# A change to a kernel

A Trainium2 kernel in raw Bass. Each change is traced through the code before it is run; then its result is given, and at the end why.

## The inputs

From the reference program:

~~~python
kernel_name = 'mk_flamingo_gated_d1_seqx_r4_d8d570'
~~~

The reference program's inputs, by name, type and shape:

~~~text
x: float32 [32, 256, 256]
ctx_1024: float32 [32, 77, 256]
mask_BxS2_if0: int32 [32, 77]
g_xattn: float32 [1]
g_ffn: float32 [1]
L0_xattn_W: float32 [256, 256]
L0_xattn_b: float32 [256]
L0_ffn_w_in: float32 [1024, 256]
L0_ffn_w_out: float32 [256, 512]
L0_ffn_w1: float32 [1024, 256]
L0_ffn_w2: float32 [8, 256, 512]
L0_ffn_wg: float32 [2, 256]
L0_ffn_we: float32 [8, 256]
L0_ffn_gb: float32 [2]
L0_ffn_eb: float32 [8]
~~~

## The kernel

This version passes the check below. Parts that the changes do not touch are left out, as marked.

~~~python
from contextlib import ExitStack
import concourse.bass as bass
from concourse import mybir
F = mybir.dt.float32
R = mybir.dt.float32r
BF = mybir.dt.bfloat16
I32 = mybir.dt.int32
ALU = mybir.AluOpType
ACT = mybir.ActivationFunctionType
AX = mybir.AxisListType.X
P = 128
NB, S, D, K = 32, 256, 256, 77
H, DH = 16, 16
G = 2
KR = 100
HID = 512
NE = 8
EPS = 1e-5
NEG = -1e30
# ... lines 20 to 25 stand in the diff
        self.count = {}
        self.lists = {e: [] for e in ("pe", "act", "dve", "pool", "sp")}
    def op(self, eng, fn, *waits, mark=True):
        ev = None
        if mark:
            self.count[eng] = self.count.get(eng, 0) + 1
            ev = (eng, self.count[eng])
        self.lists[eng].append((waits, fn, eng if mark else None, 1))
        return ev
    def dma(self, eng, sem, fn, *waits):
        self.count[sem] = self.count.get(sem, 0) + 16
        self.lists[eng].append((waits, fn, sem, 16))
        return (sem, self.count[sem])
    def emit(self, eng, e):
        seen = {}
        for waits, fn, sem, inc in self.lists[eng]:
# ... lines 42 to 49 left out
            if sem is not None:
# ... lines 51 to 54 left out
class Banks:
    def __init__(self, tensors):
        self.t = tensors
        self.free = [[] for _ in tensors]
        self.n = 0
    def take(self):
        i = self.n % len(self.t)
        self.n += 1
        waits = self.free[i]
        self.free[i] = []
        return self.t[i], i, waits
    def release(self, i, *evs):
        self.free[i] = list(evs)
def build(nc, A, out):
    ctx = ExitStack()
# ... lines 70 to 79 stand in the diff
        banks = [ctx.enter_context(nc.psum_tensor(f"bank{i}", [P, 512], F)) for i in range(8)]
        PA = Banks(banks[0:5])
        PF = Banks(banks[5:8])
        def sbs(c):
            def sb(name, shape, dt=F):
                return c.enter_context(nc.sbuf_tensor(name, shape, dt))
# ... lines 86 to 95 stand in the diff
        caus = sb("caus", [P, K])
        cauT = sb("cauT", [K, K], BF)
        mhalf = sb("mhalf", [P, 2])
        mkT = sb("mkT", [K, NB], I32)
        pbias = sb("pbias", [K, NB])
        brow = sb("brow", [P, D])
        lbias = sb("lbias", [10, 1])
        winh = sb("winh", [P, 2, 1024], R)
        winl = sb("winl", [P, 2, 1024], R)
        woh = sb("woh", [P, 4, D], R)
        wol = sb("wol", [P, 4, D], R)
        wth = sb("wth", [P, 2, D], R)
        wtl = sb("wtl", [P, 2, D], R)
        wgf = sb("wgf", [P, 2, 10])
# ... lines 110 to 124 stand in the diff
        mv = sb("mv", [P, 2, 2, 2])
# ... lines 126 to 144 stand in the diff
        x2l = sb("x2l", [P, 2, 2, 512], R)
        tt = sb("tt", [P, 512])
        gf = sb("gf", [P, 2, 512])
        gh = sb("gh", [P, 4, 512], R)
# ... lines 149 to 154 stand in the diff
            return pooled[0]
        c_id0 = pool(lambda e: e.memset(ident[:, :], 0.0))
        c_cz = pool(lambda e: e.memset(caus[:, :], 0.0))
        c_id = pool(lambda e: e.affine_select(out=ident[:, :], in_=ident[:, :], compare_op=ALU.not_equal,
                    fill=1.0, base=0, pattern=[[-1, P]], channel_multiplier=1), c_id0)
        c_ca = pool(lambda e: e.affine_select(out=caus[:, :], in_=caus[:, :], compare_op=ALU.is_ge,
                    fill=NEG, base=0, pattern=[[-1, K]], channel_multiplier=1), c_cz)
        c_idb = q.op("dve", lambda e: e.tensor_copy(identb[:, :], ident[:, :]), c_id)
        c_cat = pool(lambda e: e.memset(cauT[:, :], 0.0))
# ... lines 164 to 169 stand in the diff
        c_bd = pool(lambda e: e.affine_select(out=bd[:, :], in_=bd[:, :], compare_op=ALU.is_ge, fill=0.0,
                    base=15, pattern=[[16, 8]], channel_multiplier=-1), c_bd)
        c_ks0 = q.op("dve", lambda e: e.memset(Kst[0:96, :, :, :, :].bitcast(F), 0.0))
        c_ks1 = pool(lambda e: e.memset(Kst[96:KR, :, :, :, :].bitcast(F), 1.0))
        kp = Kst[96:KR, :, :, :, :].rearrange("r s g (p j) k -> r (s g p) j k", j=2)
        for j, rows in ((0, (1, 3)), (1, (0, 2))):
            for r in rows:
# ... lines 177 to 182 stand in the diff
        c_wg1 = q.op("dve", lambda e: e.memset(wgl[:, :, :].bitcast(F), 0.0))
        d_c = q.dma("sp", "cst", lambda e: e.dma_start(mkT[:, :], A["maskT"]))
        d_c = q.dma("sp", "cst", lambda e: e.dma_start(brow[:, :], A["L0_xattn_b"].partition_broadcast(P)))
        d_c = q.dma("sp", "cst", lambda e: e.dma_start(gx[:, 0:1], A["g_xattn"].partition_broadcast(P)))
        d_c = q.dma("sp", "cst", lambda e: e.dma_start(gx[:, 1:2], A["g_ffn"].partition_broadcast(P)))
        d_c = q.dma("sp", "cst", lambda e: e.dma_start(lbias[0:2, :], A["L0_ffn_gb"].rearrange("(n a) -> n a", a=1)))
# ... lines 189 to 194 stand in the diff
        d_w1 = q.dma("sp", "w1", lambda e: e.dma_start(
            stage[:, 2048:3072].rearrange("p (c n) -> p c n", c=4), A["woutT"].rearrange("(c p) n -> p c n", p=P)))
        d_w2 = q.dma("sp", "w2", lambda e: e.dma_start(
            stage[:, 3072:3584].rearrange("p (c n) -> p c n", c=2), A["WT"].rearrange("(c p) n -> p c n", p=P)))
        def split(src, hi, lo, *w):
            a = q.op("act", lambda e: e.activation(hi, src, ACT.Copy), *w)
            return q.op("dve", lambda e: e.tensor_tensor(lo, src, hi.bitcast(F), ALU.subtract), a, *w), a
        c_tg = q.op("act", lambda e: e.activation(tg[:, 0:2], gx[:, :], ACT.Tanh), d_c)
        c_tgh = q.op("dve", lambda e: e.tensor_scalar(tg[:, 2:3], tg[:, 1:2], 0.5, None, ALU.mult), c_tg)
        c_b = q.op("dve", lambda e: e.tensor_scalar(brow[:, :], brow[:, :], tg[:, 0:1], None, ALU.mult), c_tg, d_c)
        c_pb = q.op("dve", lambda e: e.tensor_scalar(pbias[:, :], mkT[:, :], 1.0, NEGP, ALU.is_equal, ALU.mult), d_c)
        w_g, _ = split(wgf[:, :, :], wgh[:, :, 0:10], wgl[:, :, 0:10], d_c, c_wg0, c_wg1)
        w_t, _ = split(stage[:, 3072:3584].rearrange("p (c n) -> p c n", c=2), wth[:, :, :], wtl[:, :, :], d_w2)
        w_in, _ = split(stage[:, 0:2048].rearrange("p (c n) -> p c n", c=2), winh[:, :, :], winl[:, :, :], d_w0)
        w_out, _ = split(stage[:, 2048:3072].rearrange("p (c n) -> p c n", c=4), woh[:, :, :], wol[:, :, :], d_w1)
        Pt_free = [w_out]
        E = {}
        def old(name, n, *k):
            return E[(name, n, *k)] if n >= 0 else None
# ... lines 214 to 279 left out
        def transposed(src, dh, dl, w, wdst):
            bk, i, free = PA.take()
            v = bk[:, :].rearrange("p (c t) -> p c t", c=2)
            for t in range(2):
                for c in range(2):
                    last = t == 1 and c == 1
# ... lines 286 to 292 left out
        def s1(b):
            s = b % 2
            src = xt[:, b % 2, :, :]
            n = norm(src, xn[:, :, :], 0, [E["x", b]], [old("xnT", b - 1)])
            E["xn", b] = n
            yield
            h, l, m = transposed(xn[:, :, :], xTh[:, s, :, :], xTl[:, s, :, :], [n],
                                 [old("xw", b - 2), old("mm", b - 2)])
            E["xnT", b] = m
            E["xTh", b] = h
            for k, t in ((0, xTh), (1, xTl)):
                d = q.dma("sp", f"xw{s}", lambda e, k=k, t=t: e.dma_start(
                    xd[s, k].rearrange("(c p) t -> p c t", p=P), t[:, s, :, :].bitcast(F)), h, l, old("xs", b - 2))
# ... lines 306 to 315 stand in the diff
        def s2(b):
            s, gi, g = b % 2, b // G, b % G
            ks = gi % 2
            for r, k in enumerate((0, 0, 1)):
                d = q.dma("sp", f"xs{s}", lambda e, r=r, k=k: e.dma_start(
                    Xs[32 * r:32 * r + 32, s, :, :].bitcast(F), xd[s, k].rearrange("(m r) t -> r m t", r=32)),
                    E["xw", b], old("sT", b - 2))
            E["xs", b] = d
            for t in range(2):
                for f in range(4):
                    bk, i, free = PA.take()
# ... lines 327 to 342 left out
            hi = q.op("dve", lambda e: e.tensor_copy(mcat[:, s, :, 0:2, :], v), n, old("mT", b - 2))
            lo = q.op("dve", lambda e: e.tensor_tensor(mcat[:, s, :, 2:4, :], v, mcat[:, s, :, 0:2, :].bitcast(F),
# ... lines 345 to 450 left out
        def ffn1(c):
# ... lines 452 to 454 left out
            for fc in range(4):
# ... lines 456 to 473 left out
                f_ = q.op("dve", lambda e, bb=bb, g2=g2: e.tensor_tensor(gf[:, g2, :], tt[:, :], bb[:, :], ALU.mult),
# ... lines 475 to 478 left out
                h_ = q.op("act", lambda e, fc=fc, g2=g2: e.activation(gh[:, fc, :], gf[:, g2, :], ACT.Copy), f_,
                          old("so", c - 1))
                l_ = pool(lambda e, fc=fc, g2=g2: e.tensor_tensor(
# ... lines 482 to 486 left out
            bk, i, free = PF.take()
            n = 0
            for cc in range(2):
# ... lines 490 to 494 left out
                if cc == 0:
                    yield
            E["lgm", c] = m
            a = q.op("act", lambda e, bk=bk: e.activation(lgT[:, :], bk[0:10, :], ACT.Identity, bias=lbias[:, 0:1]), m, d_c,
                     old("lgt", c - 1))
            PF.release(i, a)
            yield
            bk, i, free = PF.take()
            for t in range(4):
                m = q.op("pe", lambda e, t=t, bk=bk: e.transpose(
# ... lines 505 to 511 stand in the diff
            for hb in range(2):
                b = 2 * c + hb
                bk, i, free = PF.take()
                v = bk[:, :].rearrange("p (t n) -> p t n", t=2)
                for t in range(2):
                    o = hb * S + t * P
                    n = 0
                    for fc in range(4):
                        for x, w in ((gh, woh), (gh, wol), (gl, woh)):
                            m = q.op("pe", lambda e, t=t, fc=fc, x=x, w=w, n=n, o=o, v=v: e.matmul(
                                v[:, t, :], x[:, fc, o:o + P], w[:, fc, :], start=n == 0, stop=n == 11),
                                w_out, *parts[fc], *free, mark=t == 1 and n == 11)
                            n += 1
                        if fc == 1 or (fc == 3 and t == 0):
# ... lines 526 to 538 stand in the diff
            gens = [(f(i - n), at) for n, f, at in SLOTS if 0 <= i - n < NB]
            if i % 2 == 0 and i < NB:
                gens.append((kv(i // 2), (0, 2, 4, 6, 8)))
            for slot in range(10):
                for g_, at in gens:
                    if slot in at:
                        next(g_)
                while done[0] < PIECES * (10 * (i - 5) + slot - LATE) // 20:
                    next(behind, None)
                    done[0] += 1
            for g_, at in gens:
                assert next(g_, "end") == "end"
            if i % 2 == 1 and i < NB - 1:
                kv_load(i // 2 + 1)
# ... lines 553 to 563 stand in the diff
        for _ in shared:
            pass
        end1 = [(n, v) for n, v in q.count.items()]
        ph1.close()
        ph2 = ExitStack()
# ... lines 569 to 736 stand in the diff
        def _(e):
            q.emit("sp", e)
        @block.scalar
        def _(e):
            q.emit("act", e)
        @block.vector
        def _(e):
            q.emit("dve", e)
        @block.gpsimd
        def _(e):
            q.emit("pool", e)
        @block.tensor
        def _(e):
            q.emit("pe", e)
def kernel(**inputs):
# ... lines 752 to 754 left out
    from concourse.bass_utils import run_bass_kernel_spmd as _run
    a = {k: _np.asarray(v) for k, v in inputs.items()}
    arrays = {k: a[k] for k in ("x", "ctx_1024", "mask_BxS2_if0", "g_xattn", "g_ffn", "L0_xattn_b", "L0_ffn_gb",
                                "L0_ffn_eb")}
    arrays["maskT"] = a["mask_BxS2_if0"].T
    arrays["ctxT"] = a["ctx_1024"].transpose(0, 2, 1)
    arrays["WT"] = a["L0_xattn_W"].T
    arrays["winT"] = a["L0_ffn_w_in"].T
    arrays["woutT"] = a["L0_ffn_w_out"].T
    arrays["w1T"] = a["L0_ffn_w1"].T
# ... lines 765 to 770 stand in the diff
        v = _np.ascontiguousarray(v)
        ins[f"in_{n}"] = v
        aps[n] = nc.dram_tensor(f"in_{n}", v.shape, _mybir.dt.from_np(v.dtype), kind="ExternalInput").ap()
    o = nc.dram_tensor("out_0", (NB, S, D), _mybir.dt.float32, kind="ExternalOutput").ap()
    build(nc, aps, o)
    r = _run(nc, [ins], core_ids=[0])
    return r.results[0]["out_0"]
~~~

## The check

Each version is built for the chip and then run in the instruction-level simulator with its race detector on. The run must end, and the outputs must be finite and agree with the reference within bounds. A version can fail by a data race, a semaphore race, a deadlock, NaN or inf, wrong values, a read of memory that it has not written, or a refusal by the build. The simulator fills memory that was never written with NaN and refuses most reads of bytes that still belong to an earlier tile.

## Change 1, to the kernel above

~~~diff
--- before.py
+++ after.py
@@ -20,6 +20,10 @@
 NEGP = -3e38
 PIECES = 27
 LATE = 1
+NT = NB * S
+NC = 12
+NTILE = 76
+NPAD = 96
 class Queues:
     def __init__(self, sems):
         self.sems = sems
@@ -70,10 +74,11 @@
     with ctx:
         names = ["pe", "act", "dve", "pool", "w0", "w1", "w2", "w3", "cst", "gl", "wst", "mk0", "mk1", "kf0", "kf1", "vf0", "vf1",
                  "kd0", "kd1", "x0", "x1", "x2", "xs0", "xs1", "mt0", "mt1", "xw0", "xw1", "mw0", "mw1", "kw0", "kw1", "xr0", "xr1", "xr2", "xr3", "xr4", "yn0", "yn1", "yr0", "yr1",
-                 "ly0", "ly1", "o0", "o1", "wa", "wb"]
+                 "ly0", "ly1", "ly2", "o0", "o1", "wa", "wb", "pre", "sc", "rc"]
         sems = {n: ctx.enter_context(nc.semaphore("s_" + n)) for n in names}
         q = Queues(sems)
-        y = nc.dram_tensor("y_dram", (NB * S, 2 * D), F, kind="Internal").ap()
+        y = nc.dram_tensor("y_dram", (NT + 1, 2 * D), F, kind="Internal").ap()
+        tab = nc.dram_tensor("tab_dram", (NC * NT + NPAD * P, 4), F, kind="Internal").ap()
         xd = nc.dram_tensor("xd_dram", (2, 2, D, S), F, kind="Internal").ap()
         md = nc.dram_tensor("md_dram", (2, 32, S), F, kind="Internal").ap()
         kdr = nc.dram_tensor("kd_dram", (2, 2, G, D, K), F, kind="Internal").ap()
@@ -86,10 +91,22 @@
             return sb
         sb = sbs(ctx)
         ident = sb("ident", [P, P])
-        LG = sb("LG", [P, 64, 10])
+        w2a = sb("w2a", [P, NE * 4 * 2 * D], R)
+        Pt = sb("Pt", [P, H, S])
+        onesb = sb("onesb", [P, P], BF)
+        Cc = sb("Cc", [P, 9, NC], BF)
         gx = sb("gx", [P, 2])
         tg = sb("tg", [P, 3])
-        ones8 = sb("ones8", [P, 2])
+        used = [0]
+        def carve(rows, shape):
+            n = 1
+            for k in shape:
+                n *= k
+            v = w2a[0:rows, used[0]:used[0] + n]
+            used[0] += n
+            names = "abcd"[0:len(shape)]
+            return v.rearrange("p (" + " ".join(names) + ") -> p " + " ".join(names),
+                               **{names[i]: shape[i] for i in range(len(shape))})
         ph1 = ExitStack()
         sb = sbs(ph1)
         identb = sb("identb", [P, P], BF)
@@ -110,15 +127,14 @@
         wgh = sb("wgh", [P, 2, P], R)
         wgl = sb("wgl", [P, 2, P], R)
         mk = sb("mk", [P, 2, G, K], I32)
-        rmf = sb("rmf", [P, K])
         rmb = sb("rmb", [P, 2, 2, K], BF)
         kf = sb("kf", [P, 2 * G, K])
         khi = sb("khi", [P, 2 * G, K], R)
         klo = sb("klo", [P, 2 * G, K], R)
         vf = sb("vf", [K, G, D])
         Vau = sb("Vau", [K, 2, G, H, 32])
-        Kst = sb("Kst", [KR, 2, G, H, K], R)
-        Kbd = sb("Kbd", [P, 2, G, H, K], R)
+        Kst = carve(KR, [2, G, H, K])
+        Kbd = carve(P, [2, G, H, K])
         xt = sb("xt", [P, 2, 2, D])
         bd = sb("bd", [P, 8])
         st = sb("st", [P, 2, 2, 6])
@@ -126,19 +142,18 @@
         ve = sb("ve", [P, 2, 2])
         rs = sb("rs", [P, 2, 2])
         xn = sb("xn", [P, 2, D])
-        xTh = sb("xTh", [P, 2, 2, S], R)
+        xTh = carve(P, [2, 2, S])
         xTl = sb("xTl", [P, 2, 2, S], R)
-        Xs = sb("Xs", [KR, 2, 8, S], R)
+        Xs = carve(KR, [2, 8, S])
         mx = sb("mx", [P, 2, 2, H])
         mneg = sb("mneg", [P, 2, 2, H])
         mcat = sb("mcat", [P, 2, 2, 4, 8], R)
         mT = sb("mT", [32, 2, S], R)
-        Pt = sb("Pt", [P, H, S])
         OT = sb("OT", [P, 4, S])
         rden = sb("rden", [P, 2, H])
         att = sb("att", [P, 2, H, DH])
-        aTh = sb("aTh", [P, 2, S], R)
-        aTl = sb("aTl", [P, 2, S], R)
+        aTh = carve(P, [2, S])
+        aTl = carve(P, [2, S])
         x1 = sb("x1", [P, 5, 2, D])
         xn2 = sb("xn2", [P, 2, D])
         x2h = sb("x2h", [P, 2, 2, 512], R)
@@ -149,6 +164,18 @@
         gl = sb("gl", [P, 4, 512], R)
         res = sb("res", [P, 2, 2, D])
         lgT = sb("lgT", [10, 512])
+        LG = sb("LG", [P, 4, 4, 10])
+        upb = sb("upb", [P, P], BF)
+        io12 = sb("io12", [P, NC])
+        l4 = sb("l4", [P, 8, 4])
+        ge4 = sb("ge4", [P, 8, 4])
+        s4t = sb("s4t", [P, 8, 4])
+        c6 = sb("c6", [P, 8, 6])
+        R1 = sb("R1", [P, 8, 8])
+        OH = sb("OH", [P, 8, NC], BF)
+        OHR = sb("OHR", [P, 8, NC])
+        rec = sb("rec", [P, 8, 4])
+        slot = sb("slot", [P, 8], I32)
         pooled = [None]
         def pool(fn, *waits):
             pooled[0] = q.op("pool", fn, pooled[0], *waits)
@@ -164,6 +191,9 @@
         c_cat = pool(lambda e: e.affine_select(out=cauT[:, :], in_=cauT[:, :], compare_op=ALU.is_ge,
                      fill=NEGP, base=0, pattern=[[1, K]], channel_multiplier=-1), c_cat)
         c_mh = pool(lambda e: e.memset(mhalf[:, :], -0.5))
+        c_up = pool(lambda e: e.memset(upb[:, :], 1.0))
+        c_up = pool(lambda e: e.affine_select(out=upb[:, :], in_=upb[:, :], compare_op=ALU.is_ge, fill=0.0,
+                    base=-1, pattern=[[1, P]], channel_multiplier=-1), c_up)
         c_bd = pool(lambda e: e.memset(bd[:, :], 1.0))
         c_bd = pool(lambda e: e.affine_select(out=bd[:, :], in_=bd[:, :], compare_op=ALU.is_ge, fill=0.0,
                     base=0, pattern=[[-16, 8]], channel_multiplier=1), c_bd)
@@ -177,6 +207,13 @@
                 c_ks1 = pool(lambda e, j=j, r=r: e.affine_select(
                     out=kp[:, :, j, :], in_=kp[:, :, j, :].bitcast(F), compare_op=ALU.not_equal, fill=0.0,
                     base=-r, pattern=[[0, 2 * G * 8], [0, K]], channel_multiplier=1), c_ks1)
+        c_on = q.op("dve", lambda e: e.memset(onesb[:, :], 1.0))
+        c_on = q.op("dve", lambda e: e.memset(Cc[:, 0, :], 0.0))
+        c_rc = q.op("dve", lambda e: e.memset(rec[:, :, :], 0.0))
+        pre = OHR[:, :, :].rearrange("p a c -> p (a c)")
+        c_pr = q.op("dve", lambda e: e.memset(pre, 0.0))
+        c_pr = q.op("dve", lambda e: e.memset(pre.rearrange("p (n c) -> p n c", c=4)[:, :, 0:1].bitcast(I32), NT), c_pr)
+        c_zr = q.op("dve", lambda e: e.memset(res[0:1, 0, :, :], 0.0))
         c_va = q.op("dve", lambda e: e.memset(Vau[:, :, :, :, :], 0.0))
         c_va1 = q.op("dve", lambda e: e.memset(Vau[:, :, :, :, 16:17], 1.0), c_va)
         c_wg0 = q.op("dve", lambda e: e.memset(wgh[:, :, :].bitcast(F), 0.0))
@@ -189,6 +226,7 @@
         d_c = q.dma("sp", "cst", lambda e: e.dma_start(lbias[2:10, :], A["L0_ffn_eb"].rearrange("(n a) -> n a", a=1)))
         d_c = q.dma("sp", "cst", lambda e: e.dma_start(wgf[:, :, 0:2], A["wgT"].rearrange("(c p) n -> p c n", p=P)))
         d_c = q.dma("sp", "cst", lambda e: e.dma_start(wgf[:, :, 2:10], A["weT"].rearrange("(c p) n -> p c n", p=P)))
+        d_c = q.dma("sp", "cst", lambda e: e.dma_start(io12[:, :], A["io12"].partition_broadcast(P)))
         stage = Pt[:, :, :].rearrange("p h s -> p (h s)")
         d_w0 = q.dma("sp", "w0", lambda e: e.dma_start(
             stage[:, 0:2048].rearrange("p (c n) -> p c n", c=2), A["winT"].rearrange("(c p) n -> p c n", p=P)))
@@ -306,10 +344,9 @@
             E["xw", b] = d
             gi, g = b // G, b % G
             ks = gi % 2
-            pm = q.op("dve", lambda e: e.tensor_scalar(rmf[:, :], mk[:, ks, g, :], 1.0, NEG, ALU.is_equal, ALU.mult),
-                      E["mk", gi], old("rm", b - 1))
-            a = q.op("dve", lambda e: e.tensor_copy(rmb[:, s, 1, :], rmf[:, :]), pm, old("mm", b - 2))
-            a = q.op("dve", lambda e: e.tensor_tensor(rmb[:, s, 0, :], rmf[:, :], caus[:, :], ALU.add), pm, c_ca,
+            a = q.op("dve", lambda e: e.tensor_scalar(rmb[:, s, 1, :], mk[:, ks, g, :], 1.0, NEG, ALU.is_equal,
+                                                      ALU.mult), E["mk", gi], old("mm", b - 2))
+            a = q.op("dve", lambda e: e.tensor_tensor(rmb[:, s, 0, :], rmb[:, s, 1, :], caus[:, :], ALU.add), a, c_ca,
                      old("mm", b - 2))
             E["rm", b] = a
             yield
@@ -505,7 +542,7 @@
                     bk[:, 16 * t:16 * t + 10], lgT[:, t * P:(t + 1) * P], ident[0:10, 0:10]), a, *free, mark=t == 3)
             E["lgt", c] = m
             cp = q.op("dve", lambda e, bk=bk: e.tensor_copy(
-                LG[:, 4 * c:4 * c + 4, :], bk[:, 0:64].rearrange("p (t n) -> p t n", t=4)[:, :, 0:10]), m)
+                LG[:, c % 4, :, :], bk[:, 0:64].rearrange("p (t n) -> p t n", t=4)[:, :, 0:10]), m, last_route[0])
             E["LG", c] = cp
             PF.release(i, cp)
             yield
@@ -526,13 +563,107 @@
                             yield
                 r = q.op("dve", lambda e, hb=hb, b=b, v=v: e.scalar_tensor_tensor(
                     res[:, hb, :, :], v, tg[:, 2:3], x1[:, b % 5, :, :], ALU.mult, ALU.add), m, E["x1", b],
-                    old("yr", b - 2))
+                    old("yr", b - 2), d_z)
                 E["res", b] = r
                 PF.release(i, r)
                 E["yr", b] = q.dma("sp", f"yr{hb}", lambda e, hb=hb, b=b: e.dma_start(
                     y[b * S:(b + 1) * S, D:2 * D].rearrange("(t p) d -> p t d", p=P), res[:, hb, :, :]), r)
                 yield
             E["so", c] = m
+        last_route = [None]
+        ranked = []
+        def route(t0, J):
+            lg = LG[:, :, :, :].rearrange("p c t n -> p (c t) n")[:, t0 % 16:t0 % 16 + J, :]
+            chain = [last_route[0]]
+            def v(fn, *w):
+                chain[0] = q.op("dve", fn, chain[0], *w)
+                return chain[0]
+            def r(i):
+                return R1[:, i, 0:J]
+            def four(x):
+                return x.unsqueeze(2).broadcast_to([P, J, 4])
+            l4_, e4, s4_, c_ = l4[:, 0:J, :], ge4[:, 0:J, :], s4t[:, 0:J, :], c6[:, 0:J, :]
+            v(lambda e: e.tensor_tensor(r(0), lg[:, :, 1], lg[:, :, 0], ALU.is_gt), E["LG", (t0 + J - 1) // 4], d_z)
+            v(lambda e: e.tensor_tensor(r(1), lg[:, :, 1], lg[:, :, 0], ALU.subtract))
+            v(lambda e: e.scalar_tensor_tensor(r(2), r(1), -1.0, r(1), ALU.mult, ALU.min))
+            a = q.op("act", lambda e: e.activation(r(1), r(2), ACT.Exp), chain[0])
+            v(lambda e: e.tensor_scalar(r(3), r(0), -1.0, 1.0, ALU.mult, ALU.add))
+            v(lambda e: e.tensor_tensor(l4_, lg[:, :, 2:6], four(r(3)), ALU.mult))
+            v(lambda e: e.tensor_tensor(e4, lg[:, :, 6:10], four(r(0)), ALU.mult))
+            yield
+            v(lambda e: e.tensor_tensor(l4_, l4_, e4, ALU.add))
+            v(lambda e: e.tensor_reduce(r(7), l4_, AX, ALU.max))
+            v(lambda e: e.tensor_tensor(e4, l4_, four(r(7)), ALU.subtract))
+            a = q.op("act", lambda e: e.activation(e4, e4, ACT.Exp), chain[0], a)
+            v(lambda e: e.tensor_tensor(c_[:, :, 0:3], l4_[:, :, 0:1].broadcast_to([P, J, 3]), l4_[:, :, 1:4], ALU.is_ge))
+            v(lambda e: e.tensor_tensor(c_[:, :, 3:5], l4_[:, :, 1:2].broadcast_to([P, J, 2]), l4_[:, :, 2:4], ALU.is_ge))
+            v(lambda e: e.tensor_tensor(c_[:, :, 5:6], l4_[:, :, 2:3], l4_[:, :, 3:4], ALU.is_ge))
+            yield
+            v(lambda e: e.tensor_tensor(s4_[:, :, 0], c_[:, :, 0], c_[:, :, 1], ALU.add))
+            v(lambda e: e.tensor_tensor(s4_[:, :, 0], s4_[:, :, 0], c_[:, :, 2], ALU.add))
+            v(lambda e: e.tensor_scalar(s4_[:, :, 0], s4_[:, :, 0], 2.0, None, ALU.is_ge))
+            v(lambda e: e.tensor_tensor(s4_[:, :, 1], c_[:, :, 3], c_[:, :, 4], ALU.add))
+            v(lambda e: e.tensor_tensor(s4_[:, :, 1], s4_[:, :, 1], c_[:, :, 0], ALU.subtract))
+            v(lambda e: e.tensor_scalar(s4_[:, :, 1], s4_[:, :, 1], 1.0, None, ALU.is_ge))
+            v(lambda e: e.tensor_tensor(s4_[:, :, 2], c_[:, :, 5], c_[:, :, 1], ALU.subtract))
+            v(lambda e: e.tensor_tensor(s4_[:, :, 2], s4_[:, :, 2], c_[:, :, 3], ALU.is_ge))
+            yield
+            v(lambda e: e.tensor_tensor(s4_[:, :, 3], c_[:, :, 2], c_[:, :, 4], ALU.add))
+            v(lambda e: e.tensor_tensor(s4_[:, :, 3], s4_[:, :, 3], c_[:, :, 5], ALU.add))
+            v(lambda e: e.tensor_scalar(s4_[:, :, 3], s4_[:, :, 3], 1.0, None, ALU.is_le))
+            v(lambda e: e.scalar_tensor_tensor(r(4), s4_[:, :, 2], 2.0, s4_[:, :, 1], ALU.mult, ALU.add))
+            v(lambda e: e.scalar_tensor_tensor(r(4), s4_[:, :, 3], 4.0, r(4), ALU.mult, ALU.add))
+            v(lambda e: e.tensor_scalar(r(4), r(4), -1.0, 5.0, ALU.add, ALU.min))
+            v(lambda e: e.tensor_scalar(r(4), r(4), 0.0, None, ALU.max))
+            v(lambda e: e.scalar_tensor_tensor(r(4), r(0), 6.0, r(4), ALU.mult, ALU.add))
+            o = OH[:, 0:J, :]
+            v(lambda e: e.tensor_tensor(o, r(4).unsqueeze(2).broadcast_to([P, J, NC]),
+                                        io12[:, :].unsqueeze(1).broadcast_to([P, J, NC]), ALU.is_equal), d_c)
+            yield
+            if ranked:
+                jp = ranked[-1]
+                v(lambda e: e.tensor_copy(Cc[:, 0, :], Cc[:, jp, :]))
+            for j in range(J):
+                v(lambda e, j=j: e.tensor_tensor(Cc[:, j + 1, :], Cc[:, j, :], OH[:, j, :], ALU.add), c_on)
+            ranked.append(J)
+            bk, i, free = PF.take()
+            ps = bk[:, 0:J * NC]
+            q.op("pe", lambda e: e.matmul(ps, upb[:, :], o.rearrange("p j c -> p (j c)"), start=True, stop=False),
+                 c_up, c_on, chain[0], *free, mark=False)
+            m = q.op("pe", lambda e: e.matmul(ps, onesb[:, :], Cc[:, 0:J, :].rearrange("p j c -> p (j c)"),
+                                              start=False, stop=True))
+            v(lambda e: e.tensor_reduce(r(5), e4, AX, ALU.add), a)
+            v(lambda e: e.scalar_tensor_tensor(r(1), r(1), 1.0, r(5), ALU.add, ALU.mult))
+            v(lambda e: e.reciprocal(r(1), r(1)))
+            v(lambda e: e.tensor_scalar(r(1), r(1), tg[:, 2:3], None, ALU.mult))
+            v(lambda e: e.tensor_tensor(e4, e4, four(r(1)), ALU.mult))
+            v(lambda e: e.tensor_tensor(e4, e4, s4_, ALU.mult))
+            yield
+            oh = OHR[:, 0:J, :]
+            v(lambda e: e.tensor_tensor(oh, ps.rearrange("p (j c) -> p j c", c=NC), o, ALU.mult), m)
+            PF.release(i, chain[0])
+            v(lambda e: e.tensor_reduce(r(5), oh, AX, ALU.add))
+            place = v(lambda e: e.scalar_tensor_tensor(slot[:, 0:J], r(4), float(NT), r(5), ALU.mult, ALU.add),
+                      E.get("sc"))
+            yield
+            for col, order in ((1, (0, 1, 2)), (2, (3, 2, 1))):
+                k0, k1, k2 = order
+                v(lambda e, k1=k1, k2=k2: e.scalar_tensor_tensor(
+                    r(6), s4_[:, :, k1], -1.0, e4[:, :, k2], ALU.add, ALU.mult))
+                v(lambda e, k1=k1: e.tensor_tensor(r(6), e4[:, :, k1], r(6), ALU.subtract))
+                v(lambda e, k0=k0: e.scalar_tensor_tensor(r(6), s4_[:, :, k0], -1.0, r(6), ALU.add, ALU.mult))
+                v(lambda e, k0=k0, col=col: e.tensor_tensor(rec[:, 0:J, col], e4[:, :, k0], r(6), ALU.subtract),
+                  E.get("sc"))
+            last_route[0] = chain[0]
+            tok = pool(lambda e: e.iota(rec[:, 0:J, 0:1].bitcast(I32), pattern=[[P, J], [0, 1]], base=t0 * P,
+                                        channel_multiplier=1), E.get("sc"), c_rc)
+            yield
+            for j in range(J):
+                d = q.dma("pool", "sc", lambda e, j=j: e.indirect_dma_start(
+                    tab, bass.IndirectOffsetOnAxis(ap=slot[:, j:j + 1], axis=0), rec[:, j, :], None,
+                    bounds_check=NC * NT - 1, oob_is_err=False), place, last_route[0], tok, d_z)
+            E["sc"] = d
+            yield
         SLOTS = ((3, s4, (0, 3, 6)), (2, s3, (0, 1, 2, 3, 4, 5, 6, 8, 9)), (1, s2, (0, 2, 4, 6, 9)), (0, s1, (1, 5)))
         done = [0]
         def step(i, behind):
@@ -553,11 +684,25 @@
             if i + 2 < NB:
                 load_x(i + 2)
         def behind():
+            rt = iter(())
             for c in range(NB // 2):
-                yield from ffn1(c)
+                mine = c % 2 == 0 and c < NB // 2 - 2
+                for _ in ffn1(c):
+                    if not mine and ("LG", c) in E:
+                        mine = True
+                        for _ in rt:
+                            pass
+                        rt = route(4 * c, 4) if c >= NB // 2 - 2 else route(4 * c - 4, 8)
+                    next(rt, None)
+                    yield
+            for _ in rt:
+                pass
         load_x(0)
         load_x(1)
         kv_load(0)
+        d_z = q.dma("sp", "pre", lambda e: e.dma_start(y[NT:NT + 1, :], res[0:1, 0, :, :].rearrange("p t d -> p (t d)")), c_zr)
+        d_z = q.dma("sp", "pre", lambda e: e.dma_start(
+            tab.rearrange("(p k r) c -> p k (r c)", p=P, r=24), pre.unsqueeze(1).broadcast_to([P, 36, 96])), c_pr)
         shared = behind()
         for i in range(NB + 5):
             step(i, shared)
@@ -569,168 +714,174 @@
         sb = sbs(ph2)
         w1h = sb("w1h", [P, 2, 1024], R)
         w1l = sb("w1l", [P, 2, 1024], R)
-        w2h = sb("w2h", [P, 4, NE, D], R)
-        w2l = sb("w2l", [P, 4, NE, D], R)
-        wst = sb("wst", [P, 2, 2048])
-        yt = sb("yt", [P, 2, 4, 512])
-        z2h = sb("z2h", [P, 2, 512], R)
-        z2l = sb("z2l", [P, 2, 512], R)
+        yt = sb("yt", [P, 3, 4, 512])
+        z2h = sb("z2h", [P, 2, 2, 512], R)
+        z2l = sb("z2l", [P, 2, 2, 512], R)
         tt2 = sb("tt2", [P, 512])
         uu2 = sb("uu2", [P, 512])
         gf2 = sb("gf2", [P, 2, 512])
-        gh2 = sb("gh2", [P, 4, 512], R)
-        gl2 = sb("gl2", [P, 4, 512], R)
-        ot = sb("ot", [P, 2, 4, D])
-        W8 = sb("W8", [P, 64, NE])
-        T1 = sb("T1", [P, 24, 64])
-        T8 = sb("T8", [P, 3, 64, NE])
+        gh2 = sb("gh2", [P, 2, 4, 512], R)
+        gl2 = sb("gl2", [P, 2, 4, 512], R)
+        ot = sb("ot", [P, 8, D])
+        rt = sb("rt", [P, NTILE, 4])
+        sel = sb("sel", [1, 4, NTILE])
+        cnt = sb("cnt", [1, NC])
+        ci = sb("ci", [1, 2, NC], I32)
+        en = sb("en", [1, NC])
+        big = sb("big", [1, 2, NTILE, NC])
+        tv = sb("tv", [1, 4, NTILE])
+        ti = sb("ti", [1, NTILE], I32)
+        ei = sb("ei", [1, NTILE, 2], I32)
         PB = Banks(banks)
-        parts = [("w1", 0)] + [("w2", f) for f in range(4)]
-        for n, (kind, f) in enumerate(parts):
-            s = n % 2
-            if kind == "w1":
-                src = A["w1T"].rearrange("(c p) n -> p c n", p=P)
-                dst = wst[:, s, :].rearrange("p (c n) -> p c n", c=2)
-                hi, lo = w1h[:, :, :], w1l[:, :, :]
-            else:
-                src = A["w2T"][:, f * P:(f + 1) * P, :].rearrange("e p n -> p e n")
-                dst = wst[:, s, :].rearrange("p (c n) -> p c n", c=NE)
-                hi, lo = w2h[:, f, :, :], w2l[:, f, :, :]
-            d = q.dma("sp", "wa" if s == 0 else "wb", lambda e, src=src, dst=dst: e.dma_start(dst, src),
-                      *(end1 if n < 2 else [E["wsp", n - 2]]))
-            l, a = split(dst, hi, lo, d, *end1)
-            E["wsp", n] = l
-        w_all = l
-        nt = 64
-        l2 = LG[:, :, 0:2]
-        l8 = LG[:, :, 2:10].rearrange("p t (g k) -> p t g k", g=2)
+        for bi in range(8):
+            PB.release(bi, *end1)
+        w2v = w2a[:, :].rearrange("p (e f h d) -> p e f h d", e=NE, f=4, h=2)
+        stg = Pt[:, :, :].rearrange("p h s -> p (h s)")
+        d_s = q.dma("sp", "cst", lambda e: e.dma_start(sel[:, :, :], A["sel"].unsqueeze(0)), *end1)
+        bk, bi, free = PB.take()
+        jl = ranked[-1]
+        m = q.op("pe", lambda e, bk=bk: e.matmul(bk[:, 0:NC], onesb[:, :], Cc[:, jl, :], start=True, stop=True), *free)
         chain = [None]
         def v(fn, *w):
             chain[0] = q.op("dve", fn, chain[0], *w)
             return chain[0]
-        def T(i):
-            return T1[:, 2 * i:2 * i + 2, :].rearrange("p g t -> p t g")
-        ge = T8[:, 0, :, :].rearrange("p t (g k) -> p t g k", g=2)
-        wn = T8[:, 1, :, :].rearrange("p t (g k) -> p t g k", g=2)
-        w8 = W8[:, :, :].rearrange("p t (g k) -> p t g k", g=2)
-        v(lambda e: e.tensor_tensor(T1[:, 22, :], l2[:, :, 1], l2[:, :, 0], ALU.is_gt), *end1)
-        v(lambda e: e.tensor_tensor(T1[:, 23, :], l2[:, :, 1], l2[:, :, 0], ALU.subtract))
-        v(lambda e: e.scalar_tensor_tensor(T1[:, 21, :], T1[:, 23, :], -1.0, T1[:, 23, :], ALU.mult, ALU.min))
-        a = q.op("act", lambda e: e.activation(T1[:, 20, :], T1[:, 21, :], ACT.Exp), chain[0])
-        v(lambda e: e.tensor_scalar(T1[:, 20, :], T1[:, 20, :], 1.0, None, ALU.add), a)
-        v(lambda e: e.tensor_copy(T(9)[:, :, 1], T1[:, 22, :]))
-        v(lambda e: e.tensor_scalar(T(9)[:, :, 0], T1[:, 22, :], -1.0, 1.0, ALU.mult, ALU.add))
-        v(lambda e: e.tensor_reduce(T(0), l8, AX, ALU.max))
-        v(lambda e: e.tensor_tensor(ge, l8, T(0).unsqueeze(3).broadcast_to([P, nt, 2, 4]), ALU.subtract))
-        a = q.op("act", lambda e: e.activation(ge, ge, ACT.Exp), chain[0])
-        v(lambda e: e.tensor_reduce(T(1), ge, AX, ALU.add), a)
-        v(lambda e: e.tensor_tensor(T(1), T(1), T1[:, 20, :].unsqueeze(2).broadcast_to([P, nt, 2]), ALU.mult))
-        v(lambda e: e.reciprocal(T(1), T(1)))
-        v(lambda e: e.tensor_tensor(T(1), T(1), T(9), ALU.mult))
-        v(lambda e: e.tensor_scalar(T(1), T(1), tg[:, 2:3], None, ALU.mult))
-        pair = {}
-        for n, (i, j) in enumerate([(0, 1), (0, 2), (0, 3), (1, 2), (1, 3), (2, 3)]):
-            pair[i, j] = T(2 + n)
-            v(lambda e, i=i, j=j: e.tensor_tensor(pair[i, j], l8[:, :, :, i], l8[:, :, :, j], ALU.is_ge))
-        for k in range(4):
-            first = True
-            for (i, j), c_ in pair.items():
-                if k not in (i, j):
-                    continue
-                if first:
-                    if i == k:
-                        v(lambda e, k=k, c_=c_: e.tensor_copy(wn[:, :, :, k], c_))
-                    else:
-                        v(lambda e, k=k, c_=c_: e.tensor_scalar(wn[:, :, :, k], c_, -1.0, 1.0, ALU.mult, ALU.add))
-                    first = False
-                elif i == k:
-                    v(lambda e, k=k, c_=c_: e.tensor_tensor(wn[:, :, :, k], wn[:, :, :, k], c_, ALU.add))
-                else:
-                    v(lambda e, k=k, c_=c_: e.scalar_tensor_tensor(wn[:, :, :, k], wn[:, :, :, k], 1.0, c_, ALU.add,
-                                                                   ALU.subtract))
-        v(lambda e: e.tensor_scalar(wn, wn, 2.0, None, ALU.is_ge))
-        v(lambda e: e.tensor_tensor(wn, wn, ge, ALU.mult))
-        routed = v(lambda e: e.tensor_tensor(w8, wn, T(1).unsqueeze(3).broadcast_to([P, nt, 2, 4]), ALU.mult))
-        def load_y(c):
-            E["y", c] = q.dma("sp", f"ly{c % 2}", lambda e: e.dma_start(
-                yt[:, c % 2, :, :], y[c * 512:(c + 1) * 512, :].rearrange("(t p) d -> p t d", p=P)),
-                *end1, old("acc", c - 2), old("z", c - 2))
-        def ffn2(c):
+        v(lambda e, bk=bk: e.tensor_scalar(ci[:, 0, :], bk[0:1, 0:NC], float(P - 1), None, ALU.add), m)
+        PB.release(bi, chain[0])
+        v(lambda e: e.tensor_scalar(ci[:, 1, :], ci[:, 0, :], 7, None, ALU.arith_shift_right))
+        v(lambda e: e.tensor_copy(en[:, :], ci[:, 1, :]))
+        for k in range(1, NC):
+            v(lambda e, k=k: e.tensor_tensor(en[:, k:k + 1], en[:, k:k + 1], en[:, k - 1:k], ALU.add))
+        past, prod = big[:, 0, :, :], big[:, 1, :, :]
+        def tiles(x):
+            return x.unsqueeze(1).broadcast_to([1, NTILE, NC])
+        v(lambda e: e.tensor_tensor(past, sel[:, 0, :].unsqueeze(2).broadcast_to([1, NTILE, NC]), tiles(en[:, :]),
+                                    ALU.is_ge), d_s)
+        v(lambda e: e.tensor_reduce(tv[:, 0, :], past, AX, ALU.add))
+        v(lambda e: e.tensor_tensor(prod, past, tiles(en[:, :]), ALU.mult))
+        v(lambda e: e.tensor_reduce(tv[:, 1, :], prod, AX, ALU.max))
+        v(lambda e: e.scalar_tensor_tensor(tv[:, 0, :], tv[:, 0, :], float(NT // P), sel[:, 0, :], ALU.mult, ALU.add))
+        c_ti = v(lambda e: e.tensor_tensor(ti[:, :], tv[:, 0, :], tv[:, 1, :], ALU.subtract))
+        v(lambda e: e.tensor_tensor(prod, past, tiles(sel[:, 1, 0:NC]), ALU.mult))
+        v(lambda e: e.tensor_reduce(tv[:, 3, :], prod, AX, ALU.add))
+        v(lambda e: e.tensor_copy(ei[:, :, 0], tv[:, 3, :]))
+        v(lambda e: e.tensor_tensor(prod, past, tiles(sel[:, 2, 0:NC]), ALU.mult))
+        v(lambda e: e.tensor_reduce(tv[:, 2, :], prod, AX, ALU.add))
+        c_ei = v(lambda e: e.tensor_scalar(ei[:, :, 1], tv[:, 2, :], 1.0, None, ALU.add))
+        NG = NTILE // 4
+        for c in range(NG):
+            for t in range(4):
+                k = 4 * c + t
+                def load(e, k=k):
+                    at = e.value_load(ti[0:1, k:k + 1], min_val=0, max_val=(NC * NT) // P + NTILE - 1)
+                    return e.dma_start(rt[:, k, :], tab.rearrange("(k p) c -> k p c", p=P)[
+                        bass.ds(at, 1), :, :].rearrange("o p c -> (o p) c"))
+                E["rt", c] = q.dma("sp", "rc", load, c_ti, E["sc"])
+        d = q.dma("sp", "wa", lambda e: e.dma_start(
+            stg[:, 0:2048].rearrange("p (c n) -> p c n", c=2), A["w1T"].rearrange("(c p) n -> p c n", p=P)), *end1)
+        w1_ready, _ = split(stg[:, 0:2048].rearrange("p (c n) -> p c n", c=2), w1h[:, :, :], w1l[:, :, :], d, *end1)
+        for x in range(NE):
+            h = 2048 + 1024 * (x % 2)
+            d = q.dma("sp", "wb", lambda e, x=x, h=h: e.dma_start(
+                stg[:, h:h + 1024].rearrange("p (f d) -> p f d", f=4), A["w2T"][x].rearrange("(f p) d -> p f d", p=P)),
+                *end1, old("w2s", x - 2))
+            E["w2s", x], _ = split(stg[:, h:h + 1024].rearrange("p (f d) -> p f d", f=4), w2v[:, x, :, 0, :],
+                                   w2v[:, x, :, 1, :], d, *end1)
+        w2_ready = E["w2s", NE - 1]
+        def gather(c, t):
+            E["y", c, t] = q.dma("pool", f"ly{c % 3}", lambda e: e.indirect_dma_start(
+                yt[:, c % 3, t, :], None, y, bass.IndirectOffsetOnAxis(ap=rt[:, 4 * c + t, 0:1].bitcast(I32), axis=0),
+                bounds_check=NT, oob_is_err=True), E["rt", c], old("acc", c - 3, t), *end1)
+        def trans(c, t2):
             s = c % 2
-            for t2 in range(2):
+            bk, i, free = PB.take()
+            vv = bk[:, :].rearrange("p (c t) -> p c t", c=2)
+            for t in range(2):
+                for cc in range(2):
+                    m = q.op("pe", lambda e, t=t, cc=cc, vv=vv: e.transpose(
+                        vv[:, cc, t * P:(t + 1) * P], yt[:, c % 3, 2 * t2 + t, cc * P:(cc + 1) * P], ident[:, :]),
+                        E["y", c, 2 * t2 + t], *free, mark=t == 1 and cc == 1)
+            dh, dl = z2h[:, s, :, t2 * S:(t2 + 1) * S], z2l[:, s, :, t2 * S:(t2 + 1) * S]
+            h = q.op("act", lambda e, dh=dh, vv=vv: e.activation(dh, vv, ACT.Copy), m, old("hid2", c - 2), *end1)
+            l = q.op("dve", lambda e, dh=dh, dl=dl, vv=vv: e.tensor_tensor(dl, vv, dh.bitcast(F), ALU.subtract),
+                     h, old("hid2", c - 2))
+            PB.release(i, l, h)
+            E["z", c, t2] = (h, l)
+        def hidden(c, fc):
+            s = c % 2
+            (ba, ia, fa), (bb, ib, fb) = PB.take(), PB.take()
+            for bk, free, off in ((ba, fa, fc * P), (bb, fb, 512 + fc * P)):
+                n = 0
+                for cc in range(2):
+                    for w, x in ((w1h, z2h), (w1h, z2l), (w1l, z2h)):
+                        m = q.op("pe", lambda e, cc=cc, w=w, x=x, n=n, off=off, bk=bk: e.matmul(
+                            bk[:, :], w[:, cc, off:off + P], x[:, s, cc, :], start=n == 0, stop=n == 5),
+                            w1_ready, *E["z", c, 0], *E["z", c, 1], *free, mark=n == 5)
+                        n += 1
+                if bk is ba:
+                    ma = m
+            g2 = fc % 2
+            t_ = q.op("act", lambda e: e.activation(tt2[:, :], ba[:, :], ACT.Tanh, scale=0.5), ma, E.get("u2"))
+            u_ = q.op("dve", lambda e: e.scalar_tensor_tensor(
+                uu2[:, :], tt2[:, :], 1.0, ba[:, :], ALU.add, ALU.mult), t_, E.get("gf2"))
+            E["u2"] = u_
+            f_ = q.op("dve", lambda e: e.tensor_tensor(gf2[:, g2, :], uu2[:, :], bb[:, :], ALU.mult),
+                      u_, m, E.get(("glo2", g2)))
+            E["gf2"] = f_
+            PB.release(ia, u_, t_)
+            PB.release(ib, f_)
+            before = [old("so2", c - 2, t) for t in range(4)]
+            h_ = q.op("act", lambda e: e.activation(gh2[:, s, fc, :], gf2[:, g2, :], ACT.Copy), f_, *before)
+            l_ = pool(lambda e: e.tensor_tensor(
+                gl2[:, s, fc, :], gf2[:, g2, :], gh2[:, s, fc, :].bitcast(F), ALU.subtract), h_, *before)
+            E["glo2", g2] = l_
+            E["g", c, fc] = (h_, l_)
+            E["hid2", c] = m
+        def experts(c, t):
+            s = c % 2
+            k = 4 * c + t
+            o = k % 8
+            acc = None
+            for n_ in range(2):
+                val = {}
+                def expert(e, n_=n_, val=val):
+                    val[0] = e.value_load(ei[0:1, k, n_:n_ + 1], min_val=0, max_val=NE - 1)
+                q.op("pe", expert, c_ei, mark=False)
                 bk, i, free = PB.take()
-                vv = bk[:, :].rearrange("p (c t) -> p c t", c=2)
-                for t in range(2):
-                    for cc in range(2):
-                        m = q.op("pe", lambda e, t=t, cc=cc, vv=vv, t2=t2: e.transpose(
-                            vv[:, cc, t * P:(t + 1) * P], yt[:, s, 2 * t2 + t, cc * P:(cc + 1) * P], ident[:, :]),
-                            E["y", c], *free, mark=t == 1 and cc == 1)
-                dh, dl = z2h[:, :, t2 * S:(t2 + 1) * S], z2l[:, :, t2 * S:(t2 + 1) * S]
-                h = q.op("act", lambda e, dh=dh, vv=vv: e.activation(dh, vv, ACT.Copy), m, old("hid2", c - 1), *end1)
-                l = q.op("dve", lambda e, dh=dh, dl=dl, vv=vv: e.tensor_tensor(dl, vv, dh.bitcast(F), ALU.subtract), h)
-                PB.release(i, l, h)
-            E["z", c] = m
-            for fc in range(4):
-                (ba, ia, fa), (bb, ib, fb) = PB.take(), PB.take()
-                for bk, free, off in ((ba, fa, fc * P), (bb, fb, 512 + fc * P)):
-                    n = 0
-                    for cc in range(2):
-                        for w, x in ((w1h, z2h), (w1h, z2l), (w1l, z2h)):
-                            m = q.op("pe", lambda e, cc=cc, w=w, x=x, n=n, off=off, bk=bk: e.matmul(
-                                bk[:, :], w[:, cc, off:off + P], x[:, cc, :], start=n == 0, stop=n == 5),
-                                w_all, h, l, *free, mark=n == 5)
-                            n += 1
-                    if bk is ba:
-                        ma = m
-                g2 = fc % 2
-                t_ = q.op("act", lambda e, ba=ba: e.activation(tt2[:, :], ba[:, :], ACT.Tanh, scale=0.5), ma,
-                          E.get("u2"))
-                u_ = q.op("dve", lambda e, ba=ba: e.scalar_tensor_tensor(
-                    uu2[:, :], tt2[:, :], 1.0, ba[:, :], ALU.add, ALU.mult), t_, E.get("gf2"))
-                E["u2"] = u_
-                f_ = q.op("dve", lambda e, bb=bb, g2=g2: e.tensor_tensor(gf2[:, g2, :], uu2[:, :], bb[:, :], ALU.mult),
-                          u_, m, E.get(("glo2", g2)))
-                E["gf2"] = f_
-                PB.release(ia, u_, t_)
-                PB.release(ib, f_)
-                h_ = q.op("act", lambda e, fc=fc, g2=g2: e.activation(gh2[:, fc, :], gf2[:, g2, :], ACT.Copy), f_,
-                          old("so2", c - 1))
-                l_ = pool(lambda e, fc=fc, g2=g2: e.tensor_tensor(
-                    gl2[:, fc, :], gf2[:, g2, :], gh2[:, fc, :].bitcast(F), ALU.subtract), h_, old("so2", c - 1))
-                E["glo2", g2] = l_
-            E["hid2", c] = m
+                vv = bk[:, :].rearrange("p (h d) -> p h d", h=2)
+                for fc in range(4):
+                    w = [c_ei, w2_ready, *E["g", c, fc], *free]
+                    q.op("pe", lambda e, fc=fc, vv=vv, val=val: e.matmul(
+                        vv, gh2[:, s, fc, t * P:(t + 1) * P],
+                        w2v[:, bass.ds(val[0], 1), fc, :, :].rearrange("p o h d -> p (o h) d"),
+                        start=fc == 0, stop=False, skip_group_check=True), *w, mark=False)
+                    m = q.op("pe", lambda e, fc=fc, vv=vv, val=val: e.matmul(
+                        vv[:, 0, :], gl2[:, s, fc, t * P:(t + 1) * P],
+                        w2v[:, bass.ds(val[0], 1), fc, 0, :].rearrange("p o d -> p (o d)"),
+                        start=False, stop=fc == 3, skip_group_check=True), *w, mark=fc == 3)
+                for h in range(2):
+                    src = yt[:, c % 3, t, D:2 * D] if n_ == 0 and h == 0 else ot[:, o, :]
+                    acc = q.op("dve", lambda e, vv=vv, h=h, n_=n_, src=src: e.scalar_tensor_tensor(
+                        ot[:, o, :], vv[:, h, :], rt[:, k, 1 + n_:2 + n_], src, ALU.mult, ALU.add),
+                        m, acc, E["y", c, t], E["rt", c], old("st", k - 8))
+                PB.release(i, acc)
+            E["so2", c, t] = m
+            E["acc", c, t] = acc
+            E["st", k] = q.dma("pool", f"o{o % 2}", lambda e: e.indirect_dma_start(
+                out.rearrange("b s d -> (b s) d"), bass.IndirectOffsetOnAxis(ap=rt[:, k, 0:1].bitcast(I32), axis=0),
+                ot[:, o, :], None, bounds_check=NT - 1, oob_is_err=False), acc)
+        for c in range(3):
             for t in range(4):
-                acc = None
-                for ep in range(4):
-                    bk, i, free = PB.take()
-                    vv = bk[:, :].rearrange("p (e n) -> p e n", e=2)
-                    n = 0
-                    for fc in range(4):
-                        for x, w in ((gh2, w2h), (gh2, w2l), (gl2, w2h)):
-                            m = q.op("pe", lambda e, t=t, fc=fc, x=x, w=w, n=n, vv=vv, ep=ep: e.matmul(
-                                vv, x[:, fc, t * P:(t + 1) * P], w[:, fc, 2 * ep:2 * ep + 2, :],
-                                start=n == 0, stop=n == 11), l_, *free, mark=n == 11)
-                            n += 1
-                    for k in range(2):
-                        e_ = 2 * ep + k
-                        src = yt[:, s, t, D:2 * D] if e_ == 0 else ot[:, s, t, :]
-                        acc = q.op("dve", lambda e, vv=vv, k=k, e_=e_, t=t, src=src: e.scalar_tensor_tensor(
-                            ot[:, s, t, :], vv[:, k, :], W8[:, 4 * c + t, e_:e_ + 1], src, ALU.mult, ALU.add),
-                            m, acc, routed, E["y", c], old("st", c - 2))
-                    PB.release(i, acc)
-            E["so2", c] = m
-            E["acc", c] = acc
-            E["st", c] = q.dma("sp", f"o{s}", lambda e: e.dma_start(
-                out.rearrange("b s d -> (b s) d")[c * 512:(c + 1) * 512, :].rearrange("(t p) d -> p t d", p=P),
-                ot[:, s, :, :]), acc)
-        load_y(0)
-        load_y(1)
-        for bi in range(8):
-            PB.release(bi, *end1)
-        for c in range(16):
-            ffn2(c)
-            if c + 2 < 16:
-                load_y(c + 2)
+                gather(c, t)
+        for c in range(-2, NG):
+            for k in range(4):
+                if 0 <= c + 1 < NG:
+                    hidden(c + 1, k)
+                if 0 <= c + 2 < NG and k in (1, 2):
+                    trans(c + 2, k - 1)
+                if 0 <= c:
+                    experts(c, k)
+                    if c + 3 < NG:
+                        gather(c + 3, k)
         ph2.close()
         block = ctx.enter_context(nc.Block())
         @block.sync
@@ -765,6 +916,14 @@
     arrays["w2T"] = a["L0_ffn_w2"].transpose(0, 2, 1)
     arrays["wgT"] = a["L0_ffn_wg"].T
     arrays["weT"] = a["L0_ffn_we"].T
+    pairs = [(4 * g + i, 4 * g + j) for g in range(2) for i, j in ((0, 1), (0, 2), (1, 2), (0, 3), (1, 3), (2, 3))]
+    pairs.append(pairs[-1])
+    sel = _np.zeros((4, NTILE), _np.float32)
+    sel[0] = _np.arange(NTILE)
+    for k in range(2):
+        sel[1 + k, 0:NC] = _np.diff([p_[k] for p_ in pairs])
+    arrays["sel"] = sel
+    arrays["io12"] = _np.arange(NC, dtype=_np.float32)
     nc = _bacc.Bacc("TRN2", target_bir_lowering=False, num_devices=1)
     ins, aps = {}, {}
     for n, v in arrays.items():
~~~

### Trace

1. The diff, in order:
- Constants NT=8192, NC=12, NTILE=76, NPAD=96.
- Semaphores `ly2`, `pre`, `sc`, `rc`; `y` gains a row; new DRAM `tab`.
- `w2a`, `Pt`, `onesb`, `Cc` move to `ctx`; `carve` cuts `Kst`, `Kbd`, `xTh`, `Xs`, `aTh`, `aTl` out of `w2a`; `rmf` goes.
- Small routing tiles and constants; `LG` becomes a ring of four.
- Prefill DMAs on `pre`; `route` sorts tokens into `tab` by expert pair.
- Phase 2 is rewritten: tile indices, loads on `rc`, weights on `wa`/`wb`, gathers on `ly{c%3}`, dynamic expert matmuls, scatter on `o0`/`o1`.
- Host arrays `sel`, `io12`.

2. Carve: 4928+4928+1024+4096+512+512 = 16000 floats, against 8·4·2·256 = 16384. It fits. Phase 2 writes `w2v` with `*end1`, so the carved tiles are dead by then.

3. Phase 1 space, bytes per partition. `ctx`: 512+65536+16384+256+216+8+12 = 82924. Constants and weights through `wgf`: 30762. `wgh` to `Vau`: 17832. `xt` to `xTl`: 10432. `mx` to `att`: 9344. `x1` to `gl`: 51200. `res` to `slot`: 8656. The total is 211150, against about 208 KiB. Rounding to 32 bytes adds about 300. Tight, but it fits. Phase 2 is about 200 KB.

4. Prefill: `tab` has 98304+12288 = 110592 rows = 128·36·24, and 24 rows of 4 floats are the 96 floats of `pre`. `OHR` is reused in `route` after its first `v` waits on `d_z`; `res` also waits on `d_z`. Is the second `c_pr` memset ordered after the first? It is a write after a write on one VectorE queue with no wait. The strict FIFO covers issue; the Trainium skill does not plainly state how such writes land, so a small doubt remains.

5. Routing arithmetic. The winners give w1+2·w2+4·w3−1, which is 0 to 5 for (0,1),(0,2),(1,2),(0,3),(1,3),(2,3), the host's order of `pairs`. The first gate is e0, or e1, or e2, through the masked `e4`; the second mirrors it. Counts in BF16 `Cc` are at most 64 per partition, hence exact. Tiles number at most 64+11 = 75 of 76. A tile past the end has all 12 classes in `past` and reads the padding at 768 and up, filled with token 8192, the zero row; its store is dropped by `bounds_check=NT - 1`. The values hold.

6. `LG` ring: the copy for c=4 overwrites slot 0 and waits `last_route[0]`. `behind` drains the earlier route before the next, so c=0,1 were consumed. PF banks: `route` holds one over one yield; three banks rotate, and the visible steps of `ffn1` take two at most. Part of `ffn1` is left out, so no more is claimed.

7. Semaphore `sc`: eight scatters are issued, and `E["sc"] = d` is the last count. `place` of the next route waits that full count before any further increment, so each wait is for everything issued. `pre` is waited at 32, its total. Both are sound.

8. Semaphore `rc`. Loop `for c in range(NG)`, `for t in range(4)`: `E["rt", c] = q.dma("sp", "rc", load, c_ti, E["sc"])`. Each dma adds 16, so E["rt",0] = 64, E["rt",1] = 128, a middle one E["rt",9] = 640, the last E["rt",18] = 1216. All 76 loads wait for the same `c_ti` and `E["sc"]` and for nothing of each other, so they are issued back to back on SP. The consumer is `gather(0, 0)`, which waits `E["rt", c]`, meaning `rc` ≥ 64, with loads 4, 5, 6 and later in flight on the same semaphore.

9. Could the SP queue's order make 64 mean "loads 0 to 3 have landed"? The Trainium skill's DMA page says completion is not FIFO per issuing engine: engines finish independently, and two DMAs in flight sharing one semaphore let a later one's early increments fill the count. A load is 128 partitions of 16 bytes and spreads over 16 engines, so increments of load 4 on quick engines can meet the 64 while load 3 lacks a slow one. The gather would then use an unlanded index from `rt`. No other wait on `gather` names these loads, so nothing closes this.

10. Semaphore `ly0`: for c=0, gathers t=0..3 have counts 16, 32, 48, 64, with no wait among them for their predecessors. `trans(0, 0)` waits `E["y", 0, 0]` and `E["y", 0, 1]`, i.e. 16 and 32, while t=2 and t=3 run. SWDGE posts one increment from each of 16 engines, so the same mixing applies. `experts` waits partial counts too.

11. Semaphores `o0`/`o1`: tile k waits `old("st", k - 8)`. For k=8 that is `o0` ≥ 16, while stores k=2, 4, 6 are already queued on `o0`; their increments can meet it. Four are in flight where the removed code waited `st` of c−2, with one store per semaphore outstanding.

12. Semaphore `wb`: x=0 and x=1 are both issued after `end1`, and `old("w2s", -2)` is None. The split of x=0 waits `wb` ≥ 16, which x=1's increments can help fill. The removed code put two such loads on `wa` and `wb` apart. Four places share the pattern.

13. Other phase 2 hazards. Reuse of `yt` waits `acc` of c−3, which follows hidden, which follows the transposes; closed. `gh2` waits `so2` of c−2 for all t. Pool order at c=0, k=0: the `hidden(1,0)` subtract, store 0, then `gather(3,0)`; each waits for work already issued, so no cycle. `ei` and `ti` are read by `value_load` after `c_ei` and `c_ti`.

14. Weighing: arithmetic, space and slot reuse hold. The faults are intermediate counts of a shared DMA semaphore, on `wb`, `rc`, `ly` and `o`. On every schedule such a wait has several increments able to meet it, so a detector that follows that rule should report it, at the start of phase 2. The `c_pr` pair is weaker. What remains uncertain is whether the detector takes DMAs of one queue as ordered. The forecast is a semaphore race.

Verdict before the run: it fails with a semaphore race (chance of passing: 40 in 100).

### Result

The version failed with a semaphore race.

~~~text
SemaphoreRace: Pool (I-10206) waits for semaphore $150 s_rc >= 64, which can be met by SP (I-1033) (incremented it to 16), SP (I-1047) (incremented it to 32), SP (I-1061) (incremented it to 48), SP (I-1075) (incremented it to 64) and also by SP (I-1061) (incremented it to 48), SP (I-1075) (incremented it to 64), SP (I-1089) (incremented it to 80), SP (I-1103) (incremented it to 96): on hardware the wait may pass after either.
~~~

## Trying a fix

Steps 8 and 9 found it: Pool's gather waits `s_rc` >= 64, which SP's loads counted to 80 and 96 can also meet. Steps 10 to 12 name the same slip on `ly`, `o` and `wb`. Step 4's unchained `c_pr` pair gets its missing wait.

~~~diff
--- before.py
+++ after.py
@@ -75,5 +75,5 @@
         names = ["pe", "act", "dve", "pool", "w0", "w1", "w2", "w3", "cst", "gl", "wst", "mk0", "mk1", "kf0", "kf1", "vf0", "vf1",
                  "kd0", "kd1", "x0", "x1", "x2", "xs0", "xs1", "mt0", "mt1", "xw0", "xw1", "mw0", "mw1", "kw0", "kw1", "xr0", "xr1", "xr2", "xr3", "xr4", "yn0", "yn1", "yr0", "yr1",
-                 "ly0", "ly1", "ly2", "o0", "o1", "wa", "wb", "pre", "sc", "rc"]
+                 "ly0", "ly1", "ly2", "o0", "o1", "o2", "o3", "o4", "o5", "o6", "o7", "wa", "wb", "pre", "sc", "rc"]
         sems = {n: ctx.enter_context(nc.semaphore("s_" + n)) for n in names}
         q = Queues(sems)
@@ -776,5 +776,7 @@
                     return e.dma_start(rt[:, k, :], tab.rearrange("(k p) c -> k p c", p=P)[
                         bass.ds(at, 1), :, :].rearrange("o p c -> (o p) c"))
-                E["rt", c] = q.dma("sp", "rc", load, c_ti, E["sc"])
+                d_r = q.dma("sp", "rc", load, c_ti, E["sc"])
+        for c in range(NG):
+            E["rt", c] = d_r
         d = q.dma("sp", "wa", lambda e: e.dma_start(
             stg[:, 0:2048].rearrange("p (c n) -> p c n", c=2), A["w1T"].rearrange("(c p) n -> p c n", p=P)), *end1)
@@ -782,5 +784,5 @@
         for x in range(NE):
             h = 2048 + 1024 * (x % 2)
-            d = q.dma("sp", "wb", lambda e, x=x, h=h: e.dma_start(
+            d = q.dma("sp", f"w{x % 2}", lambda e, x=x, h=h: e.dma_start(
                 stg[:, h:h + 1024].rearrange("p (f d) -> p f d", f=4), A["w2T"][x].rearrange("(f p) d -> p f d", p=P)),
                 *end1, old("w2s", x - 2))
@@ -800,5 +802,5 @@
                     m = q.op("pe", lambda e, t=t, cc=cc, vv=vv: e.transpose(
                         vv[:, cc, t * P:(t + 1) * P], yt[:, c % 3, 2 * t2 + t, cc * P:(cc + 1) * P], ident[:, :]),
-                        E["y", c, 2 * t2 + t], *free, mark=t == 1 and cc == 1)
+                        E["y", c, 3], *free, mark=t == 1 and cc == 1)
             dh, dl = z2h[:, s, :, t2 * S:(t2 + 1) * S], z2l[:, s, :, t2 * S:(t2 + 1) * S]
             h = q.op("act", lambda e, dh=dh, vv=vv: e.activation(dh, vv, ACT.Copy), m, old("hid2", c - 2), *end1)
@@ -863,9 +865,9 @@
                     acc = q.op("dve", lambda e, vv=vv, h=h, n_=n_, src=src: e.scalar_tensor_tensor(
                         ot[:, o, :], vv[:, h, :], rt[:, k, 1 + n_:2 + n_], src, ALU.mult, ALU.add),
-                        m, acc, E["y", c, t], E["rt", c], old("st", k - 8))
+                        m, acc, E["y", c, 3], E["rt", c], old("st", k - 8))
                 PB.release(i, acc)
             E["so2", c, t] = m
             E["acc", c, t] = acc
-            E["st", k] = q.dma("pool", f"o{o % 2}", lambda e: e.indirect_dma_start(
+            E["st", k] = q.dma("pool", f"o{o}", lambda e: e.indirect_dma_start(
                 out.rearrange("b s d -> (b s) d"), bass.IndirectOffsetOnAxis(ap=rt[:, k, 0:1].bitcast(I32), axis=0),
                 ot[:, o, :], None, bounds_check=NT - 1, oob_is_err=False), acc)
~~~

Consumers of `rt` wait for 1216, the total of `rc`. Each `yt` slot is awaited at its fourth gather, recorded before any reader, and the next gather follows `acc`. Eight `o` semaphores match eight `ot` slots; weight loads alternate on `w0` and `w1`, reused after `end1`. Six more semaphores stay within the 256 on the core, of which some are reserved. No wait targets later work, so no cycle appears. The dynamic scatters, or a data race hidden so far, remain the risk. Chance of passing: 77 in 100.

The patched version passed the check.

The pass confirms the shared counts as the fault; it tests no hunk alone, and the patched version was not run on a chip. "its missing wait" is false: the failing line already ends `NT), c_pr)`, and the printed diff holds no edit to it. The patch cures the race but adds order: `gather(0, 0)` now waits for all 76 loads, giving up their overlap with gathers, and `trans(c, 0)` for four gathers. `wb` is declared unused.

## Why change 1 failed

The deciding rule is the Trainium skill's on DMA: completion is not FIFO per issuing engine, and increments of a later DMA on a shared semaphore can fill an earlier count.

Before the change, `ly`, `o` and the weight semaphores each had one DMA outstanding; `rc` did not exist.

A chip would be exposed too: the skill reports stale reads on trn2 from this sharing, and here the stale word is a gather index. That harm is not run.

The trace in hindsight. The forecast was right; steps 8 and 9 decided it.

Step 7's "eight scatters are issued" fails for the last two routes: `route(4 * c, 4)` issues four. The conclusion there stands, since `place` waits the last count. Step 1 says that `w2a`, `onesb` and `Cc` move to `ctx`; only `Pt` moves, and the other three are new there. Step 4 says that the second `c_pr` memset follows the first "with no wait"; its line ends in `c_pr)`, which is that wait, so the doubt there and the "weaker" pair of step 14 fall away. The forecast rests on none of these.

The result confirms that the increments of these SP loads on `rc`, though of one queue, are not taken as ordered, the doubt left in step 14. The faults of steps 10, 11 and 12 are absent from the patched version. Step 6 rested partly on the left-out body of `ffn1`.

To carry over. When a change puts several DMAs in flight on one semaphore, check each wait for an intermediate count, whatever queue issues the DMAs. It is safe only if every increment that it does not count is ordered after the wait or after the increments that it counts; otherwise wait for the total of everything that can be outstanding, or give the DMAs separate semaphores.
